# A change to a kernel

A Trainium2 kernel in Tile. Each change is traced through the code before it is run; then its result is given, and at the end why.

## The inputs

From the reference program:

~~~python
kernel_name = 'mk_conv_preact_d4_conv_nhwc16_321fe6'
~~~

The reference program's inputs, by name, type and shape:

~~~text
x: float32 [1024, 16, 16, 16]
L0_conv_core0: float32 [1, 16, 16, 16]
L0_conv_core1: float32 [16, 16, 16, 16]
L0_conv_core2: float32 [16, 16, 16, 1]
L1_conv_conv1_w: float32 [16, 1, 3, 3]
L1_conv_conv1_b: float32 [16]
L1_conv_conv2_w: float32 [16, 1, 3, 3]
L1_conv_conv2_b: float32 [16]
L1_conv_fc0_w: float32 [128, 48]
L1_conv_fc0_b: float32 [128]
L1_conv_fc1_w: float32 [16, 128]
L1_conv_fc1_b: float32 [16]
L2_conv_filters: float32 [3, 3, 16, 16]
L2_conv_bias: float32 [16]
L3_conv_conv1_w: float32 [16, 1, 3, 3]
L3_conv_conv1_b: float32 [16]
L3_conv_conv2_w: float32 [16, 1, 3, 3]
L3_conv_conv2_b: float32 [16]
L3_conv_fc0_w: float32 [128, 48]
L3_conv_fc0_b: float32 [128]
L3_conv_fc1_w: float32 [16, 128]
L3_conv_fc1_b: float32 [16]
~~~

## The kernel

This version passes the check below. Parts that the changes do not touch are left out, as marked.

~~~python
from collections import defaultdict
from contextlib import ExitStack
import concourse.bass as bass
import concourse.tile as tile
from concourse import mybir
from concourse._compat import with_exitstack
from concourse.masks import make_identity
F32 = mybir.dt.float32
BF16 = mybir.dt.bfloat16
AF = mybir.ActivationFunctionType
ALU = mybir.AluOpType
AX = mybir.AxisListType
ENG = mybir.EngineType
ORDERED = {ENG.PE, ENG.DVE, ENG.Activation, ENG.Pool, ENG.SP}
PSUM = bass.MemoryType.PSUM
B, S, C = 1024, 16, 16
P = 128
NB = 512
NCH = B // NB
NL = 32
HID = 128
# ... lines 22 to 35 left out
def row_tiles(r):
    lines = defaultdict(list)
# ... lines 38 to 45 left out
    tiles = defaultdict(lambda: [None, None])
# ... lines 47 to 66 left out
def conv_preact_kernel(ctx: ExitStack, tc: tile.TileContext, a: dict, out: bass.AP):
    nc = tc.nc
    V, A, G, T = nc.vector, nc.scalar, nc.gpsimd, nc.tensor
    ctx.enter_context(tc.manual_schedule(engines=ORDERED))
    const = ctx.enter_context(tc.tile_pool(name="const", bufs=1))
    big = ctx.enter_context(tc.tile_pool(name="big", bufs=1))
    dram = ctx.enter_context(tc.tile_pool(name="dram", bufs=1, space=bass.MemoryType.DRAM))
    XN = [big.tile([P, NL, NB], F32, tag=f"xn{i}", name=f"xn{i}") for i in range(2)]
# ... lines 75 to 79 left out
    xr = [dram.tile([2, S, P, NB], F32, tag=f"xr{n}", name=f"xr{n}") for n in range(NCH)]
    pool = {}
    def stage(es, sb, ps):
        for key, sizes, kw in (("sb", sb, {}), ("ps", ps, {"space": PSUM})):
            p = es.enter_context(
                tc.tile_pool(name=f"{key}{len(pool)}", bufs=1, reuse_waits="tile", **kw)
            )
            pool[key] = p, sizes
        pool[len(pool)] = None
    def work(shape, tag, name, dt=F32):
        p, sizes = pool["sb"]
        return p.tile(shape, dt, tag=tag, name=name, bufs=sizes[tag])
    either = [0]
    def bank(shape, tag, name):
        p, sizes = pool["ps"]
        if tag == "mw":
            either[0] ^= 1
            tag = "mw"[either[0]]
        return p.tile(shape, F32, tag=tag, name=name, bufs=sizes[tag])
# ... lines 99 to 123 left out
    for hf in range(2):
        rows = slice(64 * hf, 64 * hf + 64)
# ... lines 126 to 155 left out
    nca = dict(
# ... lines 157 to 159 left out
        w1=pack[:, 769:833].rearrange("p (v m) -> p v m", v=2),
    )
    def nca_weights(pre, room):
# ... lines 163 to 212 left out
        def dense0():
            pt = psum([16, 3, HID], pre + "pt")
# ... lines 215 to 233 left out
        def dense1():
            pt = psum([P, 16], pre + "pt1")
# ... lines 236 to 248 left out
        def taps():
            for n, terms in enumerate(TERMS):
                for s, kw in terms:
                    rows = slice(32 * s, 32 * s + 3)
                    V.tensor_copy(tk[rows, n], tc3[rows, :, kw])
            for s in range(3):
                for g in range(4):
                    r0 = 32 * g + 3 * s
# ... lines 257 to 262 left out
        def order():
            for f in range(2):
                for k in range(3 - f):
                    for g in range(4):
                        qs = [q for q in (1, 2, 3) if channel(q, k, g) + f >= C]
# ... lines 268 to 282 left out
        def slots(n, i):
            return [6 * k + 3 * n + i for k in range(3)] if n < 2 else [12 + 3 * n + i]
        turn = [0]
        def fold(n):
            steps = []
            for f in range(2):
# ... lines 289 to 301 left out
                def make(f=f, e=e):
                    pe = [bank([P, NB], "w", pre + "pe") for _ in range(2)]
                    for g in range(4):
                        rows = slice(64 * (g // 2), 64 * (g // 2) + 36)
# ... lines 306 to 309 left out
                    for g in range(4):
                        rows = slice(64 * (g // 2), 64 * (g // 2) + 36)
                        A.copy(e[rows, NB * (g % 2) : NB * (g % 2) + NB], pe[g % 2][rows])
                def send(e=e, uses=uses):
                    for k, s, v in uses:
                        for hh in range(2):
                            r0 = 64 * hh + 12 * k
                            G.dma_start(
                                wy.rearrange("q g v h s k -> v s (q g) h k")[
                                    v, s, :, 8 * hh : 8 * hh + 8
                                ],
                                e[r0 : r0 + 12].rearrange("p (h k) -> p h k", h=8),
                            )
                steps += [make, send]
            return steps
        steps = [inputs, dense0, bias_lines, bias_rows, dense1, taps, order, xpats]
# ... lines 326 to 329 left out
    def conv_weights():
# ... lines 331 to 338 left out
        with nc.allow_non_contiguous_dma(reason="weights"):
# ... lines 340 to 347 left out
            for wh in range(2):
                for y in range(3):
                    for e in range(2):
                        r0 = 32 * (y + e)
                        G.dma_start(hn[r0 + wh : r0 + 32 : 2, wh, e], f[y, 2 - 2 * wh])
            for m in range(4):
                for v in range(2):
                    G.dma_start(
                        b2[32 * m + v : 32 * m + 32 : 2], a["L2_conv_bias"].unsqueeze(1)
                    )
        def spread():
            for y in range(3):
                V.tensor_copy(fw[:, y], fn[:, y].rearrange("p (w v) o -> p w o v", v=2))
            for wh in range(2):
                V.tensor_copy(hw[:, wh, :, :, 1 - wh], hn[:, wh])
        return spread
    g_dram = dram.tile([2, 4, P, 2, 4, P], F32, tag="g_dram", name="g_dram")
    xb = {
        (b, n): dram.tile([P, S, NB], F32, tag=f"xb{b}{n}", name=f"xb{b}{n}")
# ... lines 367 to 372 left out
        ([(1, 1, 1)], {(0, 1): 1, (0, 0): -1}),
        ([(0, 0, 1), (1, 1, 1)], {(0, 0): 1, (1, 1): 1}),
        ([(1, 0, 1), (1, 1, 1)], {(0, 0): 1}),
        ([(0, 1, 1), (1, 1, -1)], {(0, 1): 1, (1, 1): 1}),
        ([(0, 0, 1), (0, 1, 1)], {(1, 1): 1}),
# ... lines 378 to 389 stand in the diff
        x = flat[:, 0:8192].rearrange("p (b t n i) -> p b t n i", b=2, t=8, n=2)
        e = flat[:, 8192:14336].rearrange("p (k t i) -> p k t i", k=3, t=8)
        return x, e
    def part_lines(p):
        return XN[p % 2][:, 0:16].rearrange("p (b t) i -> p b t i", b=2)
    mr = [
# ... lines 396 to 402 stand in the diff
        c1n = work([P, 2, NB], "t4", "core1")[:, :, 0:256]
        r = work([P, NB], "n", "cores")
        c2 = r[:, 0:256]
        c0n = r[:, 256:288].rearrange("p (t k) -> p t k", t=2)
        c0r = work([P, NB], "s", "core0")[:, 0:256].rearrange("p (t n k) -> p t n k", t=2, n=8)
# ... lines 408 to 410 left out
        for g in range(4):
            nc.sync.dma_start(
                c2[32 * g : 32 * g + 16], a["L0_conv_core2"].rearrange("r o i k -> r (o i k)")
            )
        core1 = a["L0_conv_core1"].rearrange("k o i q -> o k (i q)")
        for wv in range(4):
            for a2 in range(2):
                r0 = 64 * (wv // 2) + 32 * a2 + wv % 2
                (A if wv < 2 else G).dma_start(
                    c1n[r0 : r0 + 31 : 2],
                    core1[8 * a2 + wv : 8 * a2 + wv + 5 : 4].rearrange("h k f -> k h f"),
                )
        G.memset(room[:, 0:1024], 0.0)
        for t in range(2):
            V.tensor_copy(c0r[:, t], c0n[:, t].unsqueeze(1).broadcast_to([P, 8, S]))
        def sums():
            t = st0["A"] = work([P, 3, P], "A", "A")
            pt = bank([P, 2, P], "o", "pc0")
            for e in range(2):
                T.transpose(pt[:, e], c0r[:, e].rearrange("p n k -> p (n k)"), ident)
            pt = pt.rearrange("p e (o b i) -> p b i e o", b=2, i=8)
            for b in range(2):
                A.copy(t[:, b].rearrange("p (i e o) -> p i e o", e=2, o=8), pt[:, b])
            V.tensor_tensor(t[:, 2], t[:, 0], t[:, 1], ALU.add)
        def cores():
            for h in range(2):
                G.tensor_copy(
                    c1s[:, h, :, :, 0:16], c1n[:, h].rearrange("p (x r k) -> p x r k", x=4, r=4)
                )
            for h in range(2):
                pt = bank([P, 4, P], "o", "pc1")
# ... lines 442 to 468 stand in the diff
            if own:
                st["t"], st["q"] = parts[0](), parts[1]()
                return add(1)()
            st["t"] = work([P, 2, NB], "t4", name)
            V.tensor_tensor(st["t"], parts[0](), parts[1](), ALU.add)
# ... lines 474 to 482 left out
        def last():
            st["s"] = work([P, NB], "s", name + "s")
# ... lines 485 to 487 left out
    def squares(X, l0, n, on_act):
        def piece(l):
            def go():
                q = work([P, 2, NB], "t4", "sq")
                if on_act:
                    A.activation(q, X[:, l : l + 2], AF.Square)
                else:
                    V.tensor_tensor(q, X[:, l : l + 2], X[:, l : l + 2], ALU.mult)
                return q
            return go
        return [piece(l) for l in range(l0, l0 + n, 2)]
    def each(X, l0, n, m, op):
        def piece(l):
            def go():
                part = X[:, l : l + 2]
                V.tensor_tensor(part, part, m().unsqueeze(1).broadcast_to([P, 2, NB]), op)
            return (1.2, go)
# ... lines 505 to 512 left out
    def held(st, q=0):
        def copy():
            st["m", q] = work([P, NB], "s", "m")
            A.copy(st["m", q], st["p"])
# ... lines 517 to 519 left out
        for i, step in enumerate(steps):
# ... lines 521 to 523 left out
    def rstd(st, rows=slice(0, P)):
# ... lines 525 to 538 left out
        fn.beside = True
# ... lines 540 to 546 left out
    def norm_lines(X, on_act=True):
        parts = [lambda l=l: X[:, l : l + 2] for l in range(0, NL, 2)]
        s1, steps = line_sum(parts, "s1", False)
        s2, more = line_sum(squares(X, 0, NL, on_act), "s2", True, not on_act)
        st = {}
# ... lines 552 to 557 left out
        def keep():
            st["ve"] = work([P, NB], "n", "ve")
            V.tensor_scalar(st["ve"], st["v"], GN_EPS, None, ALU.add)
        subs = each(X, 0, NL, lambda: st["m", 0], ALU.subtract)
        mean, var = beside_dense(mean), beside_dense(var)
        steps = steps + [5, mean, 2, held(st), 2] + centred(subs, more)
# ... lines 564 to 573 left out
        steps = [(2, begin), (1.2, add)]
# ... lines 575 to 577 left out
    def parts_cw(X, on_act, paced_from=4):
        st = {}
        N = defaultdict(list)
        for q in range(4):
            l0 = 8 * q
            parts = [lambda l=l: X[:, l : l + 2] for l in range(l0, l0 + 8, 2)]
            s1, more1 = line_sum(parts, "s1", False)
            s2, more2 = line_sum(squares(X, l0, 8, on_act), "s2", True, not on_act)
# ... lines 586 to 592 left out
            rows = slice(32 * q, 32 * q + 32)
# ... lines 594 to 621 left out
    def norm_cw(X, on_act):
        st, N = parts_cw(X, on_act)
        sums, sq, hold = N["sums"], N["sq"], N["held"]
        mean, var, keep, spread = N["mean"], N["var"], N["keep"], N["spread"]
        steps = sums[0] + woven(sums[1], (2, mean[0]), (3, hold[0])) + [1] + sq[0]
# ... lines 627 to 635 left out
    def scaled(N, qs):
        steps = [N["spread"][qs[0]], 2, N["held"][qs[0]], 2]
        for q in qs:
            mul = N["mul"][q]
            if q < qs[-1]:
# ... lines 641 to 643 left out
    def load_wc(X, src):
        return [
            lambda wh=wh, h=h: nc.sync.dma_start(X[:, 16 * wh + h : 16 * wh + h + 2], rows_wc(src, wh, h, 2))
            for wh in range(2)
            for h in range(0, S, 2)
        ]
    def load_cw(X, src):
        return [
            lambda q=q, w=w: nc.sync.dma_start(
                X[:, 8 * q + w : 8 * q + w + 2], src[w : w + 2, q].rearrange("w p b -> p w b")
# ... lines 654 to 658 left out
        return t[i % 8, i // 8]
    def rows_wc(t, wh, h, n=1):
        t = t[4 * wh : 4 * wh + 4].rearrange("w q (c h) b -> (w q c) h b", h=S)
        return t[:, h : h + n]
    def rows_in(t, w):
# ... lines 664 to 670 stand in the diff
            queue.dma_start(
                slots[:, 4 * half + bg],
                a["x"][b0 : b0 + P, 8 * half : 8 * half + 8].rearrange("b h w c -> b (h w c)"),
            )
        def stats(half, bg):
            if half == 0 and bg == 0:
                st["b"] = work([P, NB], "s", "bn")[:, 0:384].rearrange(
                    "p (g k f e) -> p g k f e", g=4, k=8, f=2
                )
            x = slots[:, 4 * half + bg].rearrange("p (q g i) -> p q g i", g=8, i=2)
            for g in range(8):
                V.bn_stats(st["b"][:, bg, g, half], x[:, :, g])
        def turn(h, wh):
            pt = bank([P, 4, P], tag[0], "ptin")
            for bg in range(4):
                x = slots[:, 4 * (h // 8) + bg].rearrange("p (h w f) -> p h w f", h=8, w=2)
# ... lines 687 to 693 stand in the diff
            A.copy(st["l"][:, h % 2], pt)
            if h % 2 == 1:
                G.dma_start(
                    xr[n][wh, h - 1 : h + 1].rearrange("h p b -> p h b"), st["l"]
                )
        def aggregate(bg):
            if bg == 0:
                t = work([P, NB], "n", "small")
# ... lines 702 to 707 left out
        def root():
            V.tensor_scalar(st["ve"], st["mv"][:, :, :, 1], GN_EPS, None, ALU.add)
            A.activation(st["t"], st["ve"], AF.Sqrt)
# ... lines 711 to 717 left out
        def widen(k):
            st["e", k] = e = work([P, NB], "s", "wide").rearrange("p (g f) -> p g f", g=4)
            src = st["mv"][:, :, :, 0] if k == 0 else st["r"]
            for bg in range(4):
                V.tensor_copy(
                    e[:, bg].rearrange("p (w g i) -> p w g i", w=8, i=2),
                    src[:, bg].unsqueeze(1).unsqueeze(3).broadcast_to([P, 8, 8, 2]),
                )
        def spread(k):
            pt = bank([P, 4, P], tag[0], "ptmr")
            for bg in range(4):
                T.transpose(pt[:, bg], st["e", k][:, bg], ident)
# ... lines 730 to 739 stand in the diff
            [
                (1, lambda h=h, wh=wh: turn(h, wh))
                for b in (2 * half, 2 * half + 1)
                for wh in range(2)
                for h in range(4 * b, 4 * b + 4)
# ... lines 745 to 747 left out
        for bg in range(4):
            stat[1].insert(2 * bg + 1, (0.6, lambda bg=bg: aggregate(bg)))
        tail = [(0.2, root), (0.6, lambda: widen(0)), 1, (1, newton), (0.6, lambda: widen(1)), 1]
        return loads, stat, lines, tail, [lambda: spread(0), lambda: spread(1)], kept
    def centre_scale(out, x, n, cols, k):
        m = mr[n][:, k, cols].unsqueeze(1).broadcast_to([P, out.shape[1], cols.stop - cols.start])
        V.tensor_tensor(out, out if k else x, m, ALU.mult if k else ALU.subtract)
    def first_normed(b, i):
        X, E = part_tile(0)
# ... lines 757 to 763 stand in the diff
        def op(t, k):
            h = slice(t, t + 4)
            x = {(b, n): X[:, b, h, n] for b in range(2) for n in range(2)}
# ... lines 767 to 776 stand in the diff
    def raw_piece(b, n, l, k):
        return xr[n][l // 4 % 2, 8 * b + 4 * (l // 8) + l % 4 : 8 * b + 4 * (l // 8) + l % 4 + k].rearrange(
            "h p b -> p h b"
        )
    full = slice(0, NB)
    def part_steps(p):
        blocks = OUTER[p][0]
        L = part_lines(p).rearrange("p b t i -> p (b t) i")
        b, n, _ = blocks[0]
        fresh = (b, n) not in made
        steps = [
            (0, lambda l=l: nc.sync.dma_start(
                L[:, l : l + 4], raw_piece(b, n, l, 4) if fresh else xb[b, n][:, l : l + 4]
            ))
            for l in range(0, 16, 4)
        ] + [8]
        if fresh:
            made.add((b, n))
            for l in range(0, 16, 2):
                x = L[:, l : l + 2]
                steps += [(1.2, lambda x=x, k=k: centre_scale(x, x, n, full, k)) for k in range(2)]
                if l % 4 == 2:
# ... lines 799 to 804 stand in the diff
            made.add((b1, n1))
            t = {}
            def fetch(l):
                if l < 16:
                    t[l] = work([P, 2, NB], "t4", "piece")
                    nc.sync.dma_start(
                        t[l], raw_piece(b1, n1, l, 2) if fresh1 else xb[b1, n1][:, l : l + 2]
                    )
            def scale(l, k):
                centre_scale(t[l], t[l], n1, full, k)
                if k:
                    nc.sync.dma_start(xb[b1, n1][:, l : l + 2], t[l])
            def add(l):
                x = L[:, l : l + 2]
                V.tensor_tensor(x, x, t[l], ALU.add if sign > 0 else ALU.subtract)
            steps += [(0, lambda: fetch(0)), 4]
            for l in range(0, 16, 2):
                steps.append((0, lambda l=l: fetch(l + 2)))
                if fresh1:
# ... lines 824 to 830 stand in the diff
                xf[1][n][w // 2].rearrange("q (c v h) b -> v (q c) h b", v=2, h=S)[w % 2],
                xr[n][w // 8, :, 16 * (w % 8) : 16 * (w % 8) + 16].rearrange("h f b -> f h b"),
                accum_op=ALU.add,
            )
        return [(1, lambda w=w: add(w)) for w in vs]
    def output_steps(n):
        steps = []
        lines = xf[4][n].rearrange("w q (c v h) b -> h (q c v) w b", v=2, h=S)
        def load(h, st):
            st["x"] = work([P, 8, P], "xs", "xs")
            for g in range(4):
                nc.sync.dma_start(st["x"][32 * g : 32 * g + 32], lines[h][:, :, P * g : P * g + P])
        def turn(h, st):
            st["o"] = work([P, 4, S, S], "xo", "xo")
# ... lines 845 to 854 left out
        sts = [{} for _ in range(S)]
# ... lines 856 to 861 left out
    st0 = {}
    def layer_train():
        st = st0
        units = [(ph, q, w) for ph in range(7) for q in range(4) for w in range(2)]
        def coefs(p):
            if p == 7:
                return
            al0, al1 = al_c[:, 0:1], al_c[:, 1:2]
            A0, A1, D = (st["A"][:, j] for j in range(3))
            R = st["R", p] = work([P, P], "R", "R")
            x, s = [(D, al1), (A1, al1), (D, al0), (A0, al0), (A1, al_d), (A0, al0), (A0, al_d)][p]
            if p == 6:
                V.tensor_scalar(R, x, s, -1.0, ALU.mult, ALU.mult)
            else:
                V.tensor_scalar(R, x, s, None, ALU.mult)
            if p == 3:
                V.scalar_tensor_tensor(R, A1, al1, R, ALU.mult, ALU.add)
        def gload(u, h):
            if u >= len(units):
                return
            ph, q, w = units[u]
            g = st["g", u, h] = work([P, 4, P], "gq", "gq")
            src = g_dram[h, q].rearrange("(w k v) i o f -> w o k (v i) f", w=2, v=2)[w]
            for r in range(4):
                nc.sync.dma_start(g[32 * r : 32 * r + 32], src[r])
        def build(u, h):
            if u >= len(units):
                return
            R, g = st["R", units[u][0]], st["g", u, h]
            w = st["w", u, h] = work([P, 2, 2, 4, P], "w1" if h else "w0", "w")
            pw = [bank([P, 2, 2, P], "w", "pw") for _ in range(4)]
            for v in range(2):
                for i in range(2):
                    for r in range(4):
                        rows = slice(32 * r, 32 * r + 32)
                        T.matmul(pw[r][:, v, i], g[rows, 2 * v + i], R[rows], start=True, stop=True)
            for r in range(4):
                A.copy(
                    w.rearrange("p i b t m -> p (i b t) m")[:, :, 32 * r : 32 * r + 32].rearrange(
                        "p k (v o) -> p v k o", v=2
                    ),
                    pw[r].rearrange("p v i (k o) -> p v (i k) o", o=S),
                )
        def block(u, a2, b):
            return st["w", u, a2][:, :, b].rearrange("p i t m -> p i (t m)")
        def mix(u, what):
            if u >= len(units):
                return
# ... lines 910 to 925 stand in the diff
            return st[what, u]
        def tiles(t, a2, q, w):
            return t[4 * a2 + w : 4 * a2 + w + 3 : 2, q].rearrange("w p b -> p w b")
        def store(u):
            ph, q, w = units[u]
            r = st["r", u]
            goes = OUTER[ph][1]
            if -1 in goes.values():
                neg = work([P, 2, NB], "t4", "neg")
                A.mul(neg, r, -1.0)
            for (a2, n), sign in goes.items():
                first = all((a2, n) not in OUTER[j][1] for j in range(ph))
                src = r if sign > 0 else neg
                if first:
                    nc.sync.dma_start(tiles(xf[1][n], a2, q, w), src)
                else:
                    G.dma_start(tiles(xf[1][n], a2, q, w), src, accum_op=ALU.add)
        def pieces(u, k):
            ph, q, w = units[u]
            what, where, goes = INNER[k]
            def go(i):
                X, E = part_tile(ph)
                if i == 0:
                    if k == 0:
                        st["r", u] = work([P, 2, NB], "r", "r0")
                    st["po"] = bank([P, NB], "o", "po0")[:, 0:256]
                po, at = st["po"], 2 * k + i
                for t in range(4):
                    x = E[:, where, 4 * i + t] if isinstance(where, int) else X[:, where[0], 4 * i + t, where[1]]
# ... lines 955 to 979 stand in the diff
                    gather(u, k, po, goes)
                if u == len(units) - 1 and at == 13:
                    store(u)
            return [lambda: go(0), lambda: go(1)]
# ... lines 984 to 990 stand in the diff
                return
            for x, sign in goes.items():
                out = r[:, at[x]]
                if all(x not in INNER[j][2] for j in range(k)):
                    if sign > 0:
                        A.copy(out, po)
                    else:
                        A.mul(out, po, -1.0)
                else:
                    V.tensor_tensor(out, out, po, ALU.add if sign > 0 else ALU.subtract)
        steps = [
            [x for u in range(8 * ph, 8 * ph + 8) for k in range(7) for x in pieces(u, k)]
            for ph in range(7)
        ]
        return (coefs, gload, build, mix), steps
    conv = dict(
# ... lines 1007 to 1009 left out
    def layer_conv(X, n, other):
        st = {}
        pending = []
        def halo(k):
            steps = []
            def begin():
                st["h", k] = work([P, 2, 2, NB], "hx", "hx")
                if k == 0:
                    G.memset(st["h", k][0:32, :, 0], 0.0)
            def copy(b, wh):
                ls = [l for l in (4 * k - 1 + b, 4 * k + 1 + b) if 0 <= l < S]
                at = (ls[0] - (4 * k - 1 + b)) // 2
                l0 = 16 * (1 - wh) + ls[0]
                A.copy(
                    st["h", k][32 * b : 32 * b + 32, wh, at : at + len(ls)],
                    X[96 * wh : 96 * wh + 32, l0 : l0 + 2 * len(ls) - 1 : 2],
                )
            def piece(b, wh):
                return lambda: ((b, wh) == (0, 0) and begin(), copy(b, wh))
# ... lines 1029 to 1035 left out
        def across(h):
            rows = slice(0, 96 if h >= S - 2 else P)
            for wh in range(2):
                cols = slice(0, 32) if wh else slice(96, 128)
# ... lines 1040 to 1059 left out
        def step(*fs):
            def go():
                for f in fs:
                    f()
                st["n"] = st.get("n", 0) + 1
                if pending and st["n"] % 7 % 2 == 0:
                    pending.pop(0)()
            return go
# ... lines 1068 to 1074 left out
        steps = []
# ... lines 1076 to 1085 left out
    def layer_nca(X, n, l, L, xo=None):
        st = {}
# ... lines 1088 to 1091 left out
        def cols(hf):
# ... lines 1093 to 1111 left out
        def lines(m):
# ... lines 1113 to 1191 left out
        def turn(q, w2, r, hf):
            g0, n = (0, 4) if hf is None else (2 * hf, 2)
            pt = psum([P, 4, 4, 2, S], "ptx")[:, 0:n]
# ... lines 1195 to 1216 left out
        def plan():
# ... lines 1218 to 1221 left out
            left, ready = [4] * len(quads), [0.0] * len(quads)
            now, evacs, free_at, t, begun, f = [None] * 4, 0.0, [], 0, 0, 0
# ... lines 1224 to 1245 left out
        def step(slot):
            def go():
                t = st["slot"]
                if isinstance(slot, int):
                    q, w2, v, hf = quads[slot]
                    fc1(q, w2, v, hf, [st["hid", slot, j] for j in range(4)])
                else:
                    for x in slot:
                        tile_of_row(*x)
                go.dense = isinstance(slot, int)
                due = [fn for n, fn in later if n <= t]
                later[:] = [x for x in later if x[0] > t]
                for fn in due:
                    fn()
                st["slot"] = t + 1
            return go
# ... lines 1262 to 1287 left out
        def rest():
# ... lines 1289 to 1292 left out
    def run(layer, us, loads, *spans, by=0.0):
        start, main = layer
        start()
        loads, done = list(loads), 0
        todo = []
        for bg, lo, hi in spans:
            bg = [b if isinstance(b, tuple) else (1, b) if callable(b) else (b, None) for b in bg]
            idle = sum(b[0] for b in bg if b[1] is None) / (us * (hi - lo))
            less = min(1.0, 0.7 / idle) if idle else 1.0
            weight = sum(b[0] for b in bg if b[1] is not None)
            at = lo
            for cost, step in bg:
                if step is None:
                    at += cost * less / us
                else:
                    todo.append((at, step))
                    at += (hi - lo) * (1 - idle * less) * cost / weight
        todo.sort(key=lambda x: x[0])
        for i, step in enumerate(main):
            step()
            part = (i + 1) / len(main)
            while done < len(loads) and done < len(loads) * part / (by or 1e-9):
                loads[done]()
                done += 1
            while todo and (todo[0][0] < part or i == len(main) - 1):
                near = getattr(step, "dense", True) or i == len(main) - 1
                if getattr(todo[0][1], "beside", False) and not near:
                    break
                todo.pop(0)[1]()
    def put(L):
        return lambda: nc.sync.dma_start(pack, L["pack"])
    X1, X0 = XN
    gn = dict(t4=3, s=3, n=2)
    def steps_of(*more):
        return (lambda: None), [x for m in more for x in m]
    def now(steps):
        for step in steps:
# ... lines 1330 to 1376 stand in the diff
        stat[1] = [[(2.6, s1[1]), s2] for s1, s2 in zip(stat[1][0::2], stat[1][1::2])]
        stat[0] = [[x] for x in stat[0]]
# ... lines 1379 to 1408 stand in the diff
        bg = alone(N, 0) + alone(N, 1) + alone(N, 2) + rstd(nst, slice(0, 96)) + [3] + scaled(N, range(3))
        run(
            steps_of(phases[6]), 210, load_cw(X0, xf[1][0]) + [put(L1)], (bg, 0.12, 0.97), by=0.2
        )
    nst.clear()
    last = alone(N, 3) + rstd(nst, slice(96, 128)) + [3] + scaled(N, [3])
    nca_sb = dict(t4=2, s=3, n=2, wq=5, mask=1, f=5, hid=8, u=2, r=4, nx=1)
    nca_ps = dict(h=6, o=2)
    conv_sb, conv_ps = dict(gn, s=3, r=16, hx=2), dict(o=6, m=2)
    on_vector[0] = True
    with ExitStack() as es:
        shared[0] = "o"
        stage(es, nca_sb, nca_ps)
        run(
            layer_nca(X0, 0, 1, L1), 250, load_cw(X1, xf[1][1]), (last, 0.0, 0.21),
            (norm_cw(X1, False), 0.23, 1.0), by=0.3,
        )
        run(
            layer_nca(X1, 1, 1, L1), 245, load_wc(X0, xf[2][0]), (norm_lines(X0, False), 0.2, 1.0), by=0.3
        )
    with ExitStack() as es:
        shared[0] = "m"
        stage(es, conv_sb, conv_ps)
        (first0, main0), (first1, main1) = layer_conv(X0, 0, X1), layer_conv(X1, 1, X0)
        bg = norm_lines(X1)
        bg = bg[:-16] + woven(bg[-16:], *[(6 + i, copy) for i, copy in enumerate(first1)])
        run((lambda: now(first0), main0), 108, load_wc(X1, xf[2][1]), (bg, 0.09, 1.04), by=0.07)
        run(
            (lambda: None, main1), 108, load_cw(X0, xf[3][0]) + [put(L3)], (norm_cw(X0, True), 0.12, 1.06), by=0.07
# ... lines 1438 to 1441 left out
        run(layer_nca(X0, 0, 3, L3), 245, load_cw(X1, xf[3][1]), (norm_cw(X1, False), 0.2, 1.0), by=0.3)
    with ExitStack() as es:
        stage(es, dict(nca_sb, xs=2, xo=2), nca_ps)
# ... lines 1445 to 1467 left out
~~~

## The check

Each version is built for the chip and then run in the instruction-level simulator with its race detector on. The run must end, and the outputs must be finite and agree with the reference within bounds. A version can fail by a data race, a semaphore race, a deadlock, NaN or inf, wrong values, a read of memory that it has not written, or a refusal by the build. The simulator fills memory that was never written with NaN and refuses most reads of bytes that still belong to an earlier tile. Tile gives a tile its slot at its first write; tiles of one tag take their slots in the order in which the code first writes them, while other ready work may be reordered; a deadlock over slots is found when the kernel is built.

## Change 1, to the kernel above

~~~diff
--- before.py
+++ after.py
@@ -378,12 +378,12 @@
     ]
     INNER = [
         ("s2", (0, 0), {(1, 0): 1, (1, 1): -1}),
+        ("s5", (1, 1), {(0, 1): 1, (0, 0): -1}),
         ("w11", (1, 0), {(0, 0): 1, (1, 0): 1}),
-        ("s5", (1, 1), {(0, 1): 1, (0, 0): -1}),
+        ("s1", 0, {(0, 0): 1, (1, 1): 1}),
+        ("s7", 1, {(0, 0): 1}),
+        ("w01", 2, {(1, 1): 1}),
         ("w00", (0, 1), {(0, 1): 1, (1, 1): 1}),
-        ("w10", 1, {(1, 1): 1}),
-        ("w11", 0, {(0, 0): 1, (1, 1): 1}),
-        ("s7", 2, {(0, 0): 1}),
     ]
     def part_tile(p):
         flat = XN[p % 2].rearrange("p n b -> p (n b)")
@@ -396,7 +396,9 @@
         XN[n].rearrange("p n b -> p (n b)")[:, 14336:15360].rearrange("p (k i) -> p k i", k=2)
         for n in range(NCH)
     ]
-    raw = XN[0].rearrange("p n b -> p (n b)")[:, 10240:14336].rearrange("p (t i) -> p t i", t=8)
+    raw = XN[0].rearrange("p n b -> p (n b)")[:, 10240:14336].rearrange(
+        "p (n t i) -> p t n i", n=2, t=8
+    )
     def train_setup(room):
         c1s = room[:, 0:1024].rearrange("p (h x r k) -> p h x r k", h=2, x=4, r=4)
         c1t = room[:, 1024:2048].rearrange("p (h x m) -> p h x m", h=2, x=4)
@@ -442,27 +444,56 @@
                 for x in range(4):
                     T.transpose(pt[:, x], c1s[:, h, x].rearrange("p r k -> p (r k)"), ident)
                 A.copy(c1t[:, h], pt)
-        def early(h, ih, tag):
-            g = work([P, S, P], tag, "gw")
-            pg = [bank([P, 2, 256], "w", "pg") for _ in range(4)]
-            for r in range(4):
-                rows = slice(32 * r, 32 * r + 16)
-                for x in range(2):
-                    T.matmul(
-                        pg[r][:, x], c1t[rows, h, 2 * ih + x], c2[rows], start=True, stop=True
+        def gmul(pg, h, ih, x, r, q):
+            rows = slice(32 * r, 32 * r + 16)
+            T.matmul(
+                pg, c1t[rows, h, 2 * ih + x], c2[rows, 64 * q : 64 * q + 64], start=True, stop=True
+            )
+        def early():
+            g = work([P, 4, 4, P], "w0", "gw")
+            pg = [bank([P, 2, 4, 64], "w", "pg") for _ in range(4)]
+            for x in range(2):
+                for hi in range(4):
+                    for r in range(4):
+                        gmul(pg[r][:, x, hi], hi // 2, hi % 2, x, r, 0)
+            for x in range(2):
+                for r in range(4):
+                    f = 64 * x + 16 * r
+                    A.copy(
+                        g.rearrange("p k o f -> p (k o) f")[:, :, f : f + S],
+                        pg[r][:, x].rearrange("p k (o j) -> p (k o) j", j=S),
                     )
-            for r in range(4):
-                A.copy(
-                    g.rearrange("p o (x r j) -> p r x o j", x=2, r=4)[:, r],
-                    pg[r].rearrange("p x (o j) -> p x o j", j=S),
-                )
-            return g
-        def send(g, h, ih, qs):
-            nc.sync.dma_start(
-                g_dram[h, qs, :, ih].rearrange("q p o f -> p q o f"),
-                g[:, 4 * qs.start : 4 * qs.stop].rearrange("p (q o) f -> p q o f", o=4),
-            )
-        return sums, cores, early, send
+            for h in range(2):
+                nc.sync.dma_start(
+                    g_dram[h, 0].rearrange("p i o f -> p i (o f)"),
+                    g[:, 2 * h : 2 * h + 2].rearrange("p i o f -> p i (o f)"),
+                )
+        def piece(q, h, r0):
+            if r0 == 0:
+                st0["gl"] = work([P, 2, 4, P], "t4", "g")
+            g = st0["gl"]
+            pg = [bank([P, 2, 2, 64], tag, "pg") for tag in "mw"]
+            for x in range(2):
+                for ih in range(2):
+                    for r in range(2):
+                        gmul(pg[r][:, x, ih], h, ih, x, r0 + r, q)
+            for x in range(2):
+                for r in range(2):
+                    f = 64 * x + 16 * (r0 + r)
+                    A.copy(
+                        g.rearrange("p i o f -> p (i o) f")[:, :, f : f + S],
+                        pg[r][:, x].rearrange("p i (o j) -> p (i o) j", j=S),
+                    )
+            if r0 == 2:
+                nc.sync.dma_start(
+                    g_dram[h, q].rearrange("p i o f -> p (i o f)"),
+                    g.rearrange("p i o f -> p (i o f)"),
+                )
+        rest = [
+            (0.6, lambda q=q, h=h, r0=r0: piece(q, h, r0))
+            for q in range(1, 4) for h in range(2) for r0 in (0, 2)
+        ]
+        return sums, cores, early, rest
     def line_sum(parts, name, own, dear=False):
         st = {}
         def first():
@@ -664,7 +695,7 @@
         return t[w // 2].rearrange("q (c v h) b -> v (q c) h b", v=2, h=S)[w % 2]
     def input_steps(n, tag, queue):
         st = {}
-        slots = XN[1].rearrange("p n b -> p (n b)").rearrange("p (s f) -> p s f", s=8)
+        slots = XN[1 - n].rearrange("p n b -> p (n b)").rearrange("p (s f) -> p s f", s=8)
         X = part_lines(0)
         def load(half, bg):
             b0 = n * NB + bg * P
@@ -687,7 +718,10 @@
                 T.transpose(pt[:, bg], x[:, h % 8, wh], ident)
             pt = pt.rearrange("p g b -> p (g b)")
             if n == 0 and h < 8:
-                A.copy(X[:, 1, 4 * wh + h - 4] if h >= 4 else raw[:, 4 * wh + h], pt)
+                if h >= 4:
+                    A.copy(X[:, 1, 4 * wh + h - 4], pt)
+                else:
+                    A.copy(raw[:, 4 * wh + h], pt.rearrange("p (n i) -> p n i", n=2))
                 return
             if h % 2 == 0:
                 st["l"] = work([P, 2, NB], "t4", "lines")
@@ -730,10 +764,15 @@
             A.copy(mr[n][:, k], pt.rearrange("p g b -> p (g b)"))
         def kept(b):
             for wh in range(2):
-                G.dma_start(
-                    xr[n][wh, 4 * b : 4 * b + 4].rearrange("h p b -> p h b"),
-                    (X[:, 1] if b else raw)[:, 4 * wh : 4 * wh + 4],
-                )
+                to = xr[n][wh, 4 * b : 4 * b + 4]
+                if b:
+                    G.dma_start(to.rearrange("h p b -> p h b"), X[:, 1, 4 * wh : 4 * wh + 4])
+                    continue
+                for i in range(2):
+                    G.dma_start(
+                        to.rearrange("h p (n b) -> p h n b", n=2)[:, :, i],
+                        raw[:, 4 * wh : 4 * wh + 4, i],
+                    )
         loads = [lambda half=half, bg=bg: load(half, bg) for half in range(2) for bg in range(4)]
         stat = [[(2.6, lambda half=half, bg=bg: stats(half, bg)) for bg in range(4)] for half in range(2)]
         lines = [
@@ -757,7 +796,7 @@
         cols = slice(256 * i, 256 * i + 256)
         def op(t, k):
             x = X[:, b, t : t + 4, i]
-            centre_scale(x, x if b else raw[:, t : t + 4, cols], 0, cols, k)
+            centre_scale(x, x if b else raw[:, t : t + 4, i], 0, cols, k)
         return [(1.2, lambda t=t, k=k: op(t, k)) for t in (0, 4) for k in range(2)]
     def combined(p, ks=range(5)):
         X, E = part_tile(p)
@@ -767,10 +806,10 @@
             e = [E[:, j, h] for j in range(3)]
             out, y, z, f = [
                 (x[1, 0], x[1, 0], x[0, 0], ALU.subtract),
-                (e[1], x[0, 0], x[0, 1], ALU.add),
+                (e[0], x[0, 0], x[1, 1], ALU.add),
+                (e[1], x[1, 0], e[0], ALU.add),
+                (e[2], x[0, 0], x[0, 1], ALU.add),
                 (x[0, 1], x[0, 1], x[1, 1], ALU.subtract),
-                (e[0], x[0, 0], x[1, 1], ALU.add),
-                (e[2], x[1, 0], e[0], ALU.add),
             ][k]
             V.tensor_tensor(out, y, z, f)
         return [(1.2, lambda t=t, k=k: op(t, k)) for k in ks for t in (0, 4)]
@@ -799,6 +838,8 @@
                     steps.append((0, lambda l=l: nc.sync.dma_start(
                         xb[b, n][:, l - 2 : l + 2], L[:, l - 2 : l + 2]
                     )))
+        if p == 1:
+            return steps + from_first() + combined(p)
         if len(blocks) > 1:
             b1, n1, sign = blocks[1]
             fresh1 = (b1, n1) not in made
@@ -824,7 +865,30 @@
                     steps += [(1.2, lambda l=l, k=k: scale(l, k)) for k in range(2)]
                 steps += [(1.2, lambda l=l: add(l)), 1]
         return steps + combined(p)
-    made = set()
+    made = {(0, 0)}
+    def from_first():
+        X0, X1 = part_tile(0)[0], part_tile(1)[0]
+        def keep(b, n, t, src):
+            nc.sync.dma_start(
+                xb[0, 0][:, 8 * b + t : 8 * b + t + 4, 256 * n : 256 * n + 256], src
+            )
+        def same(b, t):
+            x = X0[:, b, t : t + 4, b]
+            keep(b, b, t, x)
+            V.tensor_tensor(X1[:, b, t : t + 4, b], X1[:, b, t : t + 4, b], x, ALU.subtract)
+        def back(b, t, st):
+            st["t"] = work([P, 4, 256], "t4", "piece")
+            V.tensor_tensor(st["t"], X0[:, b, t : t + 4, 1 - b], X0[:, 1 - b, t : t + 4, 1 - b], ALU.add)
+            keep(b, 1 - b, t, st["t"])
+        def less(b, t, st):
+            x = X1[:, b, t : t + 4, 1 - b]
+            V.tensor_tensor(x, x, st["t"], ALU.subtract)
+        steps = [(1.2, lambda b=b, t=t: same(b, t)) for b in range(2) for t in (0, 4)]
+        for b in (1, 0):
+            for t in (0, 4):
+                st = {}
+                steps += [(1.2, lambda b=b, t=t, st=st: back(b, t, st)), (1.2, lambda b=b, t=t, st=st: less(b, t, st))]
+        return steps
     def residual_steps(n, vs):
         def add(w):
             G.dma_start(
@@ -910,16 +974,17 @@
             x, y, f, out = dict(
                 s2=((1, 0), (1, 1), ALU.add, "s2"),
                 s5=((0, 0), (0, 1), ALU.add, "s5"),
+                s1=((1, 1), (0, 0), ALU.add, "s2"),
                 s7=((0, 1), (1, 1), ALU.subtract, "s5"),
-                w10=((1, 0), (0, 0), ALU.subtract, None),
-                w11=((1, 1), (0, 0), ALU.add, None),
+                w01=((1, 0), (0, 0), ALU.subtract, None),
             )[what]
+            into = block(u, 0, 1)
             x, y = block(u, *x), block(u, *y)
             if out:
                 t = st[what, u] = work([P, 2, 4, P], out, what)
                 V.tensor_tensor(t.rearrange("p i t m -> p i (t m)"), x, y, f)
             else:
-                V.tensor_tensor(x, x, y, f)
+                V.tensor_tensor(into, x, y, f)
         def matrix(u, what):
             if what[0] == "w":
                 return st["w", u, int(what[1])][:, :, int(what[2])]
@@ -955,25 +1020,26 @@
                     T.matmul(
                         po, matrix(u, what)[:, i, t], x, start=i == t == 0, stop=i == 1 and t == 3
                     )
-                if at == 0:
-                    mix(u, "s5")
                 if at == 1 and u > 0:
                     store(u - 1)
                 if at == 2:
-                    mix(u, "w10")
+                    mix(u, "s1")
                 if at == 4:
+                    mix(u, "s7")
+                if at == 5:
+                    build(u + 1, 0)
+                if at == 6:
+                    mix(u, "w01")
+                if at == 7:
+                    gload(u + 2, 0)
+                if at == 9:
                     build(u + 1, 1)
-                if at == 6:
-                    mix(u, "s7")
+                if at == 11:
                     gload(u + 2, 1)
-                if at == 7:
-                    mix(u, "w11")
-                if at == 9:
-                    build(u + 1, 0)
-                if at == 10:
-                    gload(u + 2, 0)
-                if at == 11:
+                if at == 12:
                     mix(u + 1, "s2")
+                if at == 13:
+                    mix(u + 1, "s5")
                 if at == 12 and (q, w) == (2, 0):
                     coefs(ph + 1)
                 if i == 1:
@@ -984,7 +1050,7 @@
         def gather(u, k, po, goes):
             r = st["r", u].rearrange("p a (n i) -> p (a n) i", n=2)
             at = {x: 2 * x[0] + x[1] for x in goes}
-            if k in (3, 5):
+            if k in (2, 3, 6):
                 lo, hi = sorted(at.values())
                 part = r[:, lo : hi + 1 : hi - lo]
                 V.tensor_tensor(part, part, po.unsqueeze(1).broadcast_to([P, 2, 256]), ALU.add)
@@ -1330,47 +1396,59 @@
             step = step[1] if isinstance(step, tuple) else step
             if callable(step):
                 step()
-    def beside(xs, ys):
-        pause = [(2.6, t) for t in (12, 8, 1, 1, 6, 14, 10, 18)] + [(1.6, 1)] * (len(xs) - 8)
-        return [z for x, y, (s, t) in zip(xs, ys, pause) for z in (x, s, y, s, t)]
-    L1, make1 = nca_weights("L1_conv_", XN[0][:, 0:16])
-    L3, make3 = nca_weights("L3_conv_", XN[0][:, 16:32])
+    def paused(xs):
+        pause = [12, 8, 2, 2, 6, 12, 10, 12] + [2.5] * (len(xs) - 8)
+        return [z for x, t in zip(xs, pause) for z in (x, t)]
+    L1, make1 = nca_weights("L1_conv_", XN[1][:, 0:16])
+    L3, make3 = nca_weights("L3_conv_", XN[1][:, 0:16])
     with ExitStack() as es:
-        stage(es, dict(gn, w1=2, w0=1, s2=1, s5=1, r=2, gq=3, R=2, A=1), dict(w=4, m=1, o=3))
-        sums, cores, early, send = train_setup(XN[0].rearrange("p n b -> p (n b)")[:, 8192:10240])
+        stage(es, dict(gn, w1=1, w0=2, s2=1, s5=1, r=2, gq=3, R=2, A=1), dict(w=4, m=1, o=3))
+        sums, cores, early, rest = train_setup(XN[0].rearrange("p n b -> p (n b)")[:, 8192:10240])
         tag = ["w"]
         loads, stat, lines, tail, (spread0, spread1), kept = input_steps(0, tag, nc.sync)
         now(loads)
         A.activation(work([P, NB], "n", "warm")[:, 0:1], ident[:, 0:1], AF.Sqrt)
         (coefs, gload, build, mix), phases = layer_train()
-        now([sums, cores] + stat[0] + stat[1] + lines[0][:4])
-        q0, qs = slice(0, 1), slice(1, 4)
-        gw = {}
-        for h, ih, where in ((1, 0, "w1"), (1, 1, "w1"), (0, 0, "w0"), (0, 1, "w1")):
-            g = early(h, ih, where)
-            send(g, h, ih, q0)
-            send(g, h, ih, qs)
-            i = 4 + 4 * (2 * (1 - h) + ih)
-            now(lines[0][i : i + 4] if i < 16 else [])
-            if ih == 1:
-                gload(0, h)
+        now([sums, cores] + stat[0] + stat[1])
+        coefs(0)
+        early()
+        now(lines[0][:8])
+        gload(0, 1)
+        gload(0, 0)
+        gload(1, 0)
         kept(0)
-        coefs(0)
-        now(tail[:2] + [spread0])
         build(0, 1)
-        now(tail[2:] + [spread1])
+        now(lines[0][8:12])
+        build(0, 0)
+        gload(1, 1)
+        now(lines[0][12:16])
+        kept(1)
+        now(tail[:2] + [spread0] + tail[2:] + [spread1])
+        x00, x11, x10, x01 = (first_normed(*at) for at in ((0, 0), (1, 1), (1, 0), (0, 1)))
+        now(x00[:2])
         mix(0, "s2")
-        kept(1)
-        gload(1, 1)
-        build(0, 0)
-        gload(1, 0)
-        now(first_normed(0, 0))
-        now(first_normed(1, 0) + combined(0, (0,)))
+        now(x00[2:] + x11[:2])
+        mix(0, "s5")
+        now(rest[:4])
         coefs(1)
-        tag[0] = "mw"
-        late = lines[1]
-        start = (
-            first_normed(1, 1) + first_normed(0, 1) + combined(0, (1, 2, 3, 4))
+        tag[0] = "m"
+        more = combined(0)
+        before = {
+            1: x11[2:] + rest[4:6],
+            2: x10[:2] + rest[6:8] + x10[2:] + more[0:2],
+            3: rest[8:10],
+            4: rest[10:12] + more[2:4],
+            5: more[4:6],
+            7: x01,
+            8: more[6:8],
+            9: more[8:10],
+        }
+        def with_operand(i, step):
+            return lambda: (now(before.get(i, ())), step())
+        phases[0] = [with_operand(i, step) for i, step in enumerate(phases[0])]
+        run(
+            steps_of(phases[0]), 215, (),
+            (lines[1], 0.1, 0.3), (paused(make1), 0.06, 0.64), (part_steps(1), 0.65, 0.97),
         )
         loads, stat, lines, tail, more, _ = input_steps(1, tag, G)
         tail += [(0, more[0]), 2, (0, more[1]), 2]
@@ -1379,30 +1457,21 @@
         woven_in = [
             x for j in range(2) for i in range(4) for x in stat[j][i] + lines[j][4 * i : 4 * i + 4]
         ]
-        def mixed_in(xs, ys):
-            n = len(xs)
-            return [z for i, x in enumerate(xs) for z in (*ys[2 * i : 2 * i + 2], x)] + ys[2 * n :]
         run(
-            steps_of(phases[0]), 215, (),
-            (start, 0.0, 0.08),
-            (late[:6] + mixed_in(loads[0:4], late[6:]) + loads[4:] + woven_in + tail, 0.0, 0.62),
-            (part_steps(1), 0.63, 0.98),
+            steps_of(phases[1]), 210, (),
+            ([(0, x) for x in loads] + [12] + woven_in + tail, 0.0, 0.6), (part_steps(2), 0.66, 0.97),
         )
         run(
-            steps_of(phases[1]), 210, (),
-            (beside(make1, make3), 0.0, 0.66), (part_steps(2), 0.66, 0.98),
-        )
-        run(
-            steps_of(phases[2]), 210, (), (part_steps(3), 0.05, 0.9),
-            (residual_steps(0, range(S)), 0.1, 0.9),
+            steps_of(phases[2]), 210, (), (paused(make3), 0.02, 0.6), (part_steps(3), 0.62, 0.96),
         )
         run(
             steps_of(phases[3]), 210, (), (part_steps(4), 0.05, 0.9),
-            (residual_steps(1, range(S)), 0.1, 0.9),
+            (residual_steps(0, range(S)), 0.1, 0.9),
         )
         run(
             steps_of(phases[4]), 210, (), (part_steps(5), 0.05, 0.9),
             ([lambda: conv.update(s=conv_weights()), 60, lambda: conv["s"]()], 0.0, 0.5),
+            (residual_steps(1, range(S)), 0.1, 0.9),
         )
         run(steps_of(phases[5]), 210, (), (part_steps(6), 0.05, 0.9))
         nst, N = parts_cw(X0, True, 3)
~~~

### Trace

1. Hunks in order.
- INNER: reordered; "w10" becomes "w01", and "s1" replaces the second "w11".
- `raw`: the view becomes `(n t i)` over XN[0] 10240:14336.
- `early` and `piece`: work in `w0` and `t4`, banks `w` and `m`, into g_dram.
- `slots`: XN[1-n].
- `turn`, `kept`, `first_normed`: follow the `raw` view.
- `combined`: reordered.
- `part_steps(1)`: uses `from_first`, with `made = {(0, 0)}`.
- `mix`, the `at` table and `gather`: new positions and pairs.
- Driver: `w1=1, w0=2`, rooms in XN[1], new spans, residuals one phase later.

2. Is the product algebra still right? `combined` gives x10-=x00, e0=x00+x11, e1=x10'+e0=x10+x11, e2=x00+x01, x01-=x11. INNER pairs s1=w11+w00 with E0, s7=w01-w11 with E1, and "w01" with E2. `mix(u,"w01")` writes w10-w00 through `into = block(u, 0, 1)`, and `matrix` reads `st["w", u, 0][:, :, 1]`. That is the old w10 product under a new home. The signs of all seven products match the old table.

3. Does the overwrite of w01 come too early? Its readers are s5 (mixed at 13 of the preceding unit, or in setup) and s7 (at 4). The overwrite is issued at 6, and the matmuls of k=5 are at 10 and 11. w10 is read by s2 and by this mix only, so it is intact. Closed by `if at == 6: mix(u, "w01")`.

4. Gather. k=0 first-writes r[2] and r[3]; k=1 first-writes r[1] and r[0]. `k in (2, 3, 6)` then adds to indices (0,2), (0,3) and (1,3): slices 0:3:2, 0:4:3 and 1:4:2. k=4 adds to 0 and k=5 adds to 3. No unwritten result is added to.

5. Can the one `w1` slot deadlock? The last readers of w1(u) are the matmuls at 4 and 5 and the mixes at 4 and 6; build(u+1,1) is at 9. w0(u) is read until 13, while build(u+1,0) at 5 takes the other slot, whose tile w0(u-1) ended at 13 of u-1. Slot s2: s2 read at 0,1; s1 written at 2, read at 6,7; next s2 at 12. Slot s5: s5 read at 2,3; s7 written at 4, read at 8,9; next s5 at 13. All readers precede the rewrites in program order.

6. `gq=3`: setup loads (0,1), (0,0), (1,0). `gload(1, 1)` follows both builds of unit 0, so a slot is free. Unit 0 then frees (1,0) at 5 and loads (2,0) at 7; it frees (1,1) at 9 and loads (2,1) at 11. At most three are live.

7. `early`: per r, 2×4×64 = 512 fp32, exactly one bank. Row tile r writes only `pg[r]`, so two row tiles never share a bank, which the Trainium skill's page "PSUM — Partial Sum Buffer" calls a collision. Every matmul is a single start/stop group, so clearing the bank's bits loses no sum. Columns 64x+16r with 16 rows (k o) cover all of f; hi//2 is h and hi%2 is ih. The gw tile is 2048 floats, equal to the w tile.

8. `piece`: gl is 1024 floats in t4. r0=0 fills r=0,1, r0=2 fills r=2,3, and then it is sent. Banks m and w are distinct for its two row tiles. `rest` is always taken in whole pairs inside one `now`, so no other t4 use falls between. Is each q sent before it is loaded? Units 2 and 3 use q=1 (`rest[:4]`, in setup); gload(4,0) comes at step 2·14+7=35, while q=2 and q=3 are finished before step 4.

9. Question: do c1t and E0 collide? `room` is XN[0] 8192:10240, which is E[:,0]; c1t is its upper half. `4: rest[10:12] + more[2:4]` issues the last gmul reads first, then e0. The cores tile in tag n also has its last read there; make1 starts at 0.06 of 112 steps, about step 6, after that. Closed.

10. Question: do `raw` and E1/E2 collide? raw n=0 is 10240:12288 (E1) and n=1 is 12288:14336 (E2). x00 reads n=0 in setup; e1 is written before step 5. x01 reads n=1 before step 7; e2 is written before step 8. kept(0) reads raw earlier in program order. This is why the view changed: with the old (t i) layout e1 would have covered raw lines of both column halves.

11. Operands against matmuls: x11 second half before 1, used at 3; x10' before 2, used at 4; e0 before 4, used at 6; e1 before 5, used at 8; e2 before 8, used at 10; x01' before 9, used at 12. Every operand is ready.

12. `from_first` runs at 0.65 or later, after all of `more`. Diagonal blocks of X0 are untouched. back(1): (x10-x00)+x00; back(0): (x01-x11)+x11. So xb[0,0] receives the normed block, with 8b+t and 256n matching the (b t)(n i) layout. X1 holds normed (1,0) and loses X0. The OUTER[1] line is left out; `coefs` gives A1·al1 for p=1, the w11 product, whose operand is (1,0) minus (0,0). That fits.

13. Question: slots for n=1 cover all of XN[0], including mr[0] at 14336:15360. Who reads mr[0] afterwards? part_steps(1) in phase 0 is the last n=0 norming, since (0,0) is in `made` and (1,0) is added there. Printed later entries add (1,1) and (0,1), which use mr[1] in XN[1]. The loads are issued in phase 1 after `run` has flushed phase 0, and Tile orders them behind the readers. part_steps(2) starts at 0.66, after the tail at 0.6.

14. mr[1], XN[1] 14336:15360, is written in phase 1; slot 7 of chunk 0 was last read by lines[1] by 0.3 of phase 0. The make3 room in phase 2 is 0:8192 and part data ends at 14336, so mr[1] survives to part 5.

15. Rooms: make1 (0.06 to 0.64) uses XN[1] 0:8192, the half 0 slots, already turned; lines[1] reads 8192:16384; part_steps(1) starts at 0.65. make3 ends at 0.6 of phase 2, before part_steps(3) at 0.62. The bodies of nca_weights are mostly left out. The printed fold step evacuates its banks inside the step; formerly two makes were interleaved in the same pools, so one make plus one held `lines` tile is a similar load.

16. Residuals: xf[1][1] block (0,1) is first stored in phase 2 and accumulated on in phase 4; both residuals finish before the loads from xf in phase 6 or later. `kept` sources and destinations are both [128,4,256]. All new DMAs touch SBUF and DRAM only.

17. Weighing: no fault found. The riskiest access is the reuse of XN[0] under c1t, raw and mr[0]. It is closed by the order in `before` and by `made = {(0, 0)}` with part_steps(1) ahead of the phase 1 loads. Remaining doubt is slot pressure from the hidden make steps. The forecast is that the version passes.

Verdict before the run: it passes the check (chance of passing: 85 in 100).

### Result

The version passed the check. It also gave the right result on a Trainium2 chip.

## Why change 1 passed

A near version failed with a data race:

~~~text
PsumBankConflict: PSUM bank conflict (core 0): PE WRITE(pg_552) and the earlier PE WRITE(pg_552) both use PSUM bank 7, partitions 0-31, and nothing orders them: the earlier instruction is PE instruction #151 and engine PE is only synchronized with PE instructions through #146. PSUM collision: two Tensor Engine matmuls from different row tiles (stationary operands at SBUF partitions 0 and 32, tiling mode 32x128) write the same PSUM bank quadrant (partitions 0-127 and 0-127) without ordering. The PE array runs different row tiles of one tiling mode concurrently; on trn2 this is NRT error 1004 (PSUM_COLLISION) at 4 or more fp32 columns per matmul and silently wrong sums at 1-2 columns.
[cut]
~~~

From that version to this one (the hunks that bear on the fault; 7 others are left out):

~~~diff
--- before.py
+++ after.py
@@ -471,9 +473,9 @@
                 st0["gl"] = work([P, 2, 4, P], "t4", "g")
             g = st0["gl"]
-            pg = bank([P, 2, 2, 2, 64], "m", "pg")
+            pg = [bank([P, 2, 2, 64], tag, "pg") for tag in "mw"]
             for x in range(2):
                 for ih in range(2):
                     for r in range(2):
-                        gmul(pg[:, x, r, ih], h, ih, x, r0 + r, q)
+                        gmul(pg[r][:, x, ih], h, ih, x, r0 + r, q)
             for x in range(2):
                 for r in range(2):
@@ -481,5 +483,5 @@
                     A.copy(
                         g.rearrange("p i o f -> p (i o) f")[:, :, f : f + S],
-                        pg[:, x, r].rearrange("p i (o j) -> p (i o) j", j=S),
+                        pg[r][:, x].rearrange("p i (o j) -> p (i o) j", j=S),
                     )
             if r0 == 2:
~~~

The easiest place to break is `piece`. For each `x` and `ih`, it issues `gmul` for `r` 0 and 1. With `r0 = 0` the stationary slices start at partitions 0 and 32, so consecutive matmuls use different row tiles with no ordering between them.

This version gives each its own PSUM tile: `pg = [bank([P, 2, 2, 64], tag, "pg") for tag in "mw"]`, written as `pg[r][:, x, ih]`. The near version used one tile, `bank([P, 2, 2, 2, 64], "m", "pg")`. That is 512 fp32, exactly one bank, holding both row tiles. Disjoint columns do not help.

The message reports two PE writes to `pg_552` in bank 7, from SBUF partitions 0 and 32, with PE synchronized only through #146 while the earlier write is #151. The name and the row tiles point to this tile; the exact `x` and `ih` pair is not named.

The rule comes from the message and from the Trainium skill's "PSUM — Partial Sum Buffer": two TensorE writes from different row tiles of one tiling mode must not meet in one bank and quadrant. Each matmul writes 64 columns, where the message gives error 1004; the near version's chip behaviour is not run. `early` keeps the same rule with four `w` banks, `pg[r]`.

The new `raw` view and the `before` table keep E1 and E2 from overwriting raw columns still to be read.

The trace in hindsight. Step 8 decided it, with the rule stated in step 7: "Banks m and w are distinct for its two row tiles." Step 17 ranked the XN[0] reuse as riskiest instead, though steps 9 and 10 close c1t and raw, and step 13 closes mr[0].

Step 16 is false in "`kept` sources and destinations are both [128,4,256]": this holds for `kept(0)` only; `kept(1)` moves [128,4,512].

Step 12 names its left-out `OUTER[1]` line. Step 13's "(1,0) is added there" and step 16's "first stored in phase 2" rest on left-out OUTER entries as well, and step 15's pool load on hidden make bodies. The pass settles the doubt about slot pressure: no slot deadlock was found, and the values agree with the reference.

To carry over. When small-K matmuls from different row tiles of one tiling mode are packed to save PSUM, check that their outputs do not meet unordered in one bank and quadrant; disjoint columns inside one bank do not separate them.
